# A change to a kernel

A Trainium2 kernel in raw Bass. Each change is traced through the code before it is run; then its result is given, and at the end why.

## The inputs

The reference program's inputs, by name, type and shape:

~~~text
L0_attn_x: float32 [8, 1024, 512]
L0_attn_W_in: float32 [512, 2048]
L0_attn_conv_w: float32 [1024, 1, 4]
L0_attn_conv_b: float32 [1024]
L0_attn_W_x: float32 [1024, 33]
L0_attn_A_log: float32 [1024, 16]
L0_attn_D_param: float32 [1024]
L0_attn_dt_bias: float32 [1024]
L0_attn_W_out: float32 [1024, 512]
L0_ffn_w_gate: float32 [1408, 512]
L0_ffn_w_up: float32 [1408, 512]
L0_ffn_w_down: float32 [512, 1408]
~~~

## The kernel

This version passes the check below. Parts that the changes do not touch are left out, as marked.

~~~python
from contextlib import ExitStack
import concourse.bass as bass
from concourse import mybir
F32 = mybir.dt.float32
F32R = mybir.dt.float32r
I32 = mybir.dt.int32
ALU = mybir.AluOpType
ACT = mybir.ActivationFunctionType
AX = mybir.AxisListType
P = 128
QB = 16
EXPONENT = 0x7F800000
# ... lines 13 to 15 left out
def ident_build(pool, ident, zeroed, ready):
    pool.memset(ident[:, :], 0.0).then_inc(zeroed, 1)
    pool.wait_ge(zeroed, 1)
    pool.affine_select(out=ident[:, :], in_=ident[:, :], compare_op=ALU.not_equal, fill=1.0,
                       base=0, pattern=[[-1, P]], channel_multiplier=1).then_inc(ready, 1)
class Step:
# ... lines 22 to 26 left out
    def plus(self, d):
        return Step(self.q + (self.p + d) // 4, (self.p + d) % 4) if (self.p + d) // 4 else Step(self.q, self.p + d)
    def exists(self, count):
        return not isinstance(self.q, int) or 0 <= 4 * self.q + self.p < count
    def named(self):
        return not isinstance(self.q, int) or self.q >= 0
    def at(self, per, off):
        return self.q * (4 * per) + (self.p * per + off)
    def of_parity(self):
        return self.q * 2 + (self.p // 2 + 1)
class Quant:
# ... lines 38 to 40 left out
    def buffers(self, n, width):
        def turn(ring):
            return ring[n.p % len(ring)]
        top, scale, recip = (turn(self.small)[:, r, 0:width // QB] for r in range(3))
        return top, scale, recip, turn(self.t)[:, 0:width], turn(self.m)[:, 0:width]
    def scales(self, dve, src, width, n):
        top, scale, recip, _, _ = self.buffers(n, width)
        dve.tensor_reduce(top, src.rearrange("p (b k) -> p b k", k=QB), AX.X, ALU.max,
                          apply_absolute_value=True).then_inc(self.vec, 1)
        last = n.plus(-len(self.small))
# ... lines 51 to 58 left out
    def normalise(self, pool, src, width, n):
        _, _, recip, t, _ = self.buffers(n, width)
# ... lines 61 to 63 left out
    def round(self, dve, width, n):
        _, _, _, t, m = self.buffers(n, width)
# ... lines 66 to 74 left out
    def scale_back(self, pool, out, width, n):
        _, scale, _, t, _ = self.buffers(n, width)
# ... lines 77 to 79 left out
def phase_w(nc, ctx, w_gate, w_up, w_down, gu, wd, ident):
    H, I = w_gate.shape[1], w_gate.shape[0]
    NI, NH = I // P, H // P
    def sb(name, shape, dt=F32):
        return ctx.enter_context(nc.sbuf_tensor(name, shape, dt))
    def sem(name):
        return ctx.enter_context(nc.semaphore(name))
# ... lines 87 to 91 left out
    turned = [ctx.enter_context(nc.psum_tensor(f"w_turned{p}", [P, 4, P], F32)) for p in range(2)]
# ... lines 93 to 104 left out
    def _(sp):
        for s, (src, width, _, _) in enumerate(steps):
# ... lines 107 to 110 left out
    def _(pool):
        ident_build(nc.gpsimd, ident, zeroed, ident_ready)
        for s, (_, width, _, _) in enumerate(steps):
# ... lines 114 to 117 left out
    def parts(g):
        s, b, nb = groups[g]
        _, _, dest, col = steps[s]
        return turned[g % 2][:, 0:nb, :], [d[:, b:b + nb, col:col + P] for d in dest]
    @block.vector
    def _(dve):
# ... lines 124 to 136 left out
    def _(act):
# ... lines 138 to 142 left out
    def _(pe):
        pe.wait_ge(ident_ready, 1)
        for g, (s, b, nb) in enumerate(groups):
# ... lines 146 to 148 left out
            for k in range(nb):
                last = nc.tensor.transpose(turned[g % 2][:, k, :], wq[s % 2][:, (b + k) * P:(b + k + 1) * P],
                                           ident[:, :])
            last.then_inc(w_turned, 1)
def phase_a(nc, ctx, x, gu, wd, ident, res, xnt):
    T, H = x.shape
    I = gu[0].shape[2] // 2
    KH, NI = H // P, I // P
    TILES = T // P
    CH = xnt.shape[3] // P
    JS = [(a, min(a + 512, I)) for a in range(0, I, 512)]
    TG = [(a, min(a + 4, NI)) for a in range(0, NI, 4)]
    NJ, NT = len(JS), len(TG)
    def sb(name, shape, dt=F32):
        return ctx.enter_context(nc.sbuf_tensor(name, shape, dt))
    def psum(name, shape):
        return ctx.enter_context(nc.psum_tensor(name, shape, F32))
    def sem(name):
        return ctx.enter_context(nc.semaphore(name))
# ... lines 168 to 170 left out
    half, scrap = sb("half", [P, 1]), sb("scrap", [P, 1])
# ... lines 172 to 214 left out
    def _(sp):
        def part(t):
            ahead, turned, done, due = t.plus(2), t.plus(1), t.plus(-3), t.plus(-1)
# ... lines 218 to 228 left out
            if turned.exists(TILES):
                sp.wait_ge(xnt_copied, turned.at(1, 1))
                c = turned.p * P
                dest = (xnt[turned.q, :, :, c:c + P] if isinstance(turned.q, int) else
# ... lines 233 to 239 left out
    def _(dve):
# ... lines 241 to 257 left out
        def multiply(t, j):
            a, b = JS[j]
            bank = gu_bank(t, j)
# ... lines 261 to 270 left out
        def low_x(t):
            after = t.plus(1)
            dve.wait_ge(xq_hi, after.at(1, 1))
# ... lines 274 to 276 left out
        def part(t):
            after, before, done = t.plus(1), t.plus(-1), t.plus(-3)
            has_h = t.plus(-2).exists(TILES)
            if done.exists(TILES):
                dve.wait_ge(rt_loaded[done.p % 2], done.of_parity() * 16)
                dve.wait_ge(down_done, done.at(1, 1))
                nc.vector.tensor_tensor(rt[done.p % 2][:, :], down[done.p % 2][:, :], rt[done.p % 2][:, :],
                                        ALU.add).then_inc(res_ready, 1)
# ... lines 285 to 308 left out
    def _(pool):
        pool.wait_ge(half_set, 1)
        def part(t):
            after, before = t.plus(1), t.plus(-1)
            if before.exists(TILES):
                q_h.normalise(nc.gpsimd, h[before.p][:, :], I, before)
            if after.exists(TILES):
                pool.wait_ge(ln_vec, after.at(4, 3))
                nc.gpsimd.tensor_tensor(rstd[:, 1:2], rstd[:, 0:1], half[:, :], ALU.pow).then_inc(rstd_ready, 1)
# ... lines 318 to 325 left out
    def _(act):
        def silu(t, j):
            a, b = JS[j]
            bank = gu_bank(t, j)
# ... lines 330 to 332 left out
            nc.scalar.activation(sg[bank][:, 0:b - a], gate[bank][:, 0:b - a], ACT.Silu).then_inc(sg_ready, 1)
        def high_h(t, g):
            a, b = TG[g]
            if g == 0 and t.plus(-3).exists(TILES):
                act.wait_ge(down_done, t.plus(-3).at(1, 1))
            act.wait_ge(h_turned, t.plus(-2).at(NT, g + 1))
            nc.scalar.activation(hqt[0][:, a:b, :], turn[turn_bank(t, g)][:, 0:b - a, :],
                                 ACT.Copy).then_inc(hq_hi, 1)
        def part(t):
            after = t.plus(1)
# ... lines 343 to 352 left out
            if after.exists(TILES):
                if t.exists(TILES):
                    act.wait_ge(xnt_stored, t.at(16, 16))
                act.wait_ge(x_turned, after.at(2, 1))
                nc.scalar.activation(xntb[:, :, :], turn[turn_bank(t, NT)][:, :, :],
                                     ACT.Copy).then_inc(xnt_copied, 1)
            if t.exists(TILES):
                silu(t, 2)
            if after.exists(TILES):
                act.wait_ge(x_turned, after.at(2, 2))
                nc.scalar.activation(xqt[after.p % 2][0][:, :, :], turn[turn_bank(t, NT + 1)][:, :, :],
                                     ACT.Copy).then_inc(xq_hi, 1)
        over_tiles(act, part, 1, 2)
    @block.tensor
    def _(pe):
        def split_product(out, pairs):
            for k, ((left_hi, left_lo), (right_hi, right_lo)) in enumerate(pairs):
                nc.tensor.matmul(out, left_hi, right_hi, start=(k == 0), stop=False)
                nc.tensor.matmul(out, left_hi, right_lo, start=False, stop=False)
                last = nc.tensor.matmul(out, left_lo, right_hi, start=False, stop=(k == len(pairs) - 1))
            return last
        def turn_blocks(bank, src, a, b):
            for k in range(a, b):
                last = nc.tensor.transpose(bank[:, k - a, :], src[:, k * P:(k + 1) * P], ident[:, :])
            return last
        def gate_up(t, j):
            a, b = JS[j]
            bank = gu_bank(t, j)
# ... lines 381 to 384 left out
            for c, out in ((a, gate), (I + a, up)):
                last = split_product(out[bank][:, 0:b - a], [
                    ([xqt[t.p % 2][s][:, k, :] for s in range(2)],
                     [gu[s][:, k, c:c + b - a] for s in range(2)]) for k in range(KH)])
            last.then_inc(gu_done, 1)
        def turn_h(t, g):
# ... lines 391 to 393 left out
            if g == 2:
                pe.wait_ge(hq_lo, two.at(NT, 1))
            elif t.exists(TILES):
                pe.wait_ge((xnt_copied, xq_lo)[g], t.at(1, 1))
            else:
                pe.wait_ge(hq_lo, two.at(NT, g - 1))
            turn_blocks(turn[turn_bank(t, g)], h[two.p], *TG[g]).then_inc(h_turned, 1)
        def turn_x(t, k):
            after, two = t.plus(1), t.plus(-2)
            pe.wait_ge(*((ln_vec, after.at(4, 4)), (qx_pool, after.at(2, 2)))[k])
            if two.exists(TILES):
                pe.wait_ge(hq_lo, two.at(NT, 2 + k))
            elif t.exists(TILES):
                pe.wait_ge((xq_lo, xnt_copied)[k], t.at(1, 1))
            turn_blocks(turn[turn_bank(t, NT + k)], (xn, xq)[k], 0, KH).then_inc(x_turned, 1)
        def part(t):
            after, two = t.plus(1), t.plus(-2)
# ... lines 411 to 425 left out
            if two.exists(TILES):
                if two.plus(-2).exists(TILES):
                    pe.wait_ge(res_ready, two.plus(-2).at(1, 1))
                pe.wait_ge(hq_lo, two.at(NT, NT))
# ... lines 430 to 433 left out
class Chunk:
    def __init__(self, c):
        self.c = c
    def plus(self, d):
        return Chunk(self.c + d) if d else self
    def exists(self, count):
        return not isinstance(self.c, int) or 0 <= self.c < count
    def at(self, per, off):
        return self.c * per + off
def phase_b(nc, ctx, xnt, res, ssm_d, ident, out, W_in, conv_w, conv_b, W_x, A_log, D_param, dt_bias, W_out):
    NC, KH, CL = xnt.shape[0], xnt.shape[2], xnt.shape[3]
    DI, NS = A_log.shape
    D = W_out.shape[1]
    ND, GD, NT, KC = DI // P, 4, CL // P, conv_w.shape[2]
    NR = 2 * NS + 1
    GW = GD * P
    SLOTS = 2 * NS
    assert ND == 2 * GD and NT == 4 and D == CL and GW == 512 and KC == 4
    def sb(name, shape, dt=F32):
        return ctx.enter_context(nc.sbuf_tensor(name, shape, dt))
    def psum(name, shape):
        return ctx.enter_context(nc.psum_tensor(name, shape, F32))
    def sem(name):
        return ctx.enter_context(nc.semaphore(name))
    w_in, w_out = sb("w_in", [P, KH, 2 * DI]), sb("w_out", [P, ND, D])
    w_x_raw = sb("w_x_raw", [P, ND, NR])
# ... lines 460 to 466 stand in the diff
    keep = sb("keep", [P, 2])
    dt = [sb(f"dt{g}", [P, GD, CL]) for g in range(2)]
    u = [sb(f"u{g}", [P, GD, CL]) for g in range(2)]
    acc = [sb(f"acc{g}", [P, NT, GW]) for g in range(2)]
    v = [sb(f"v{p}", [P, GD, CL]) for p in range(2)]
    h = [sb(f"hs{p}", [P, GD, CL]) for p in range(2)]
    b_rep = [sb(f"b_rep{p}", [P, CL]) for p in range(4)]
    dt_rep = sb("dt_rep", [P, CL])
    ssm_sb = sb("ssm_sb", [NR, CL])
    c_now, c_next = sb("c_now", [P, NT, NS]), sb("c_next", [P, NT, NS])
    carry = sb("carry", [P, NS, ND])
# ... lines 478 to 526 stand in the diff
             27: [("store", 0, 2)], 28: [("store", 0, 3)], 31: [("x_z",)]}
# ... lines 528 to 536 stand in the diff
        return c
    def wait(eng, sem_, value):
        if not isinstance(value, int) or value > 0:
            eng.wait_ge(sem_, value)
    def over_chunks(eng, part):
        part(Chunk(-1))
        part(Chunk(0))
        with eng.Fori(1, NC - 2) as c:
            part(Chunk(c))
        part(Chunk(NC - 2))
        part(Chunk(NC - 1))
        part(Chunk(NC))
    def copied_out(c, task):
# ... lines 550 to 559 stand in the diff
    block = ctx.enter_context(nc.Block())
    @block.sync
    def _(sp):
        for dest, src in ((w_in[:, :, :], W_in.rearrange("(k p) n -> p k n", p=P)),
                          (w_out[:, :, :], W_out.rearrange("(k p) n -> p k n", p=P)),
                          (w_x_raw[:, :, :], W_x.rearrange("(k p) n -> p k n", p=P)),
                          (taps[:, :, :], conv_w.rearrange("(k p) o n -> p k (o n)", p=P)),
                          (tap_bias[:, :], conv_b.rearrange("(k p) -> p k", p=P)),
                          (dtb[:, :], dt_bias.rearrange("(k p) -> p k", p=P)),
                          (dpar[:, :], D_param.rearrange("(k p) -> p k", p=P)),
                          (a_neg[:, :, :], A_log.rearrange("(k p) n -> p k n", p=P))):
            sp.dma_start(dest, src, allow_slow_non_contiguous=True).then_inc(weights, 16)
# ... lines 572 to 576 left out
        sp.dma_start(x_in[:, :, :], chunk_of(xnt, Chunk(0))).then_inc(x_in_loaded, 16)
        def load_b(c, k):
# ... lines 579 to 581 left out
            row = NS + k % NS
            sp.dma_start(b_rep[k % 4][:, :], ssm_rows(c, row, row + 1).broadcast_to([P, CL])).then_inc(b_loaded[k % 4], 16)
        def move(c, what, *args):
            o = whose(c, what, *args[:1])
            if what == "x_in":
                o = c.plus(2)
                if o.exists(NC):
                    wait(sp, ip_done, o.at(ND, 0))
                    sp.dma_start(x_in[:, :, :], chunk_of(xnt, o)).then_inc(x_in_loaded, 16)
            elif what == "x_z":
                o = c.plus(1)
                if o.exists(NC):
                    wait(sp, z_done, o.at(8, 0))
                    sp.dma_start(x_z[:, :, :], chunk_of(xnt, o)).then_inc(x_z_loaded, 16)
            elif what == "ssm":
                if o.exists(NC):
                    wait(sp, u_ready, o.at(8, 0))
                    wait(sp, ssm_copied, o.at(1, 1))
                    sp.dma_start(ssm_rows(o, 0, NR), ssm_sb[:, :]).then_inc(ssm_stored, 16)
                    wait(sp, ssm_stored, o.at(16, 16))
                    sp.dma_start(dt_rep[:, :], ssm_rows(o, 2 * NS, NR).broadcast_to([P, CL])).then_inc(dt_rep_loaded, 16)
            elif o.exists(NC):
                g, t = args
# ... lines 605 to 607 left out
                else:
                    wait(sp, added, o.at(8, 4 * g + t + 1))
                    sp.dma_start(token_rows(out if g else res, o, t), rt[t % 2][:, :]).then_inc(rt_stored[t % 2], 16)
        def part(c):
            for k in range(SLOTS):
                for what in SP_AT.get(k, ()):
                    move(c, *what)
                if k + 3 < SLOTS:
                    if c.exists(NC):
                        load_b(c, k + 3)
                elif c.plus(1).exists(NC):
                    load_b(c.plus(1), k + 3 - SLOTS)
        over_chunks(sp, part)
        for p in range(2):
            sp.wait_ge(rt_stored[p], 64 * NC)
    @block.gpsimd
    def _(pool):
        pool.memset(carry[:, :, :], 0.0).then_inc(const_set, 1)
# ... lines 626 to 631 stand in the diff
                if j == 0:
                    wait(pool, b_loaded[k % 4], c.at(128, 16 * (k // 4) + 16))
                if k % NS == 0:
                    wait(pool, u_ready, c.at(8, 4 * g + j + 1))
                wait(pool, scanned, c.at(128, 4 * (k - 2) + j + 1))
                nc.gpsimd.tensor_tensor(v[k % 2][:, j, :], u[g][:, j, :], b_rep[k % 4][:, :], ALU.mult).then_inc(v_ready, 1)
        def extra(c, what, g):
            o = whose(c, what, g)
            if not o.exists(NC):
                return
            if what == "y2":
                wait(pool, z_ready, o.at(2, g + 1))
                wait(pool, summed, o.at(128, 64 * g + 64))
                nc.gpsimd.tensor_tensor(sz[:, :, :], acc[g][:, :, :], sz[:, :, :], ALU.mult).then_inc(y2_ready, 1)
            else:
                for j in range(GD):
# ... lines 648 to 654 stand in the diff
        def part(c):
            for k in range(SLOTS):
                if c.exists(NC):
                    drive(c, k)
                for what in POOL_AT.get(k, ()):
                    extra(c, *what)
        over_chunks(pool, part)
    @block.scalar
    def _(act):
# ... lines 664 to 679 stand in the diff
                    wait(act, ssm_stored, o.at(16, 0))
                    wait(act, ssm_done, o.at(1, 1))
                    nc.scalar.activation(ssm_sb[:, :], mm[bank_of("ssm")][0:NR, :], ACT.Copy).then_inc(ssm_copied, 1)
                else:
                    wait(act, c_set, o.at(1, 0))
                    wait(act, ct_done, o.at(1, 1))
                    nc.scalar.activation(c_next[:, :, :], mm[bank_of("ct")][:, 0:NT * NS].rearrange("p (t s) -> p t s", t=NT),
                                         ACT.Copy).then_inc(ct_copied, 1)
                return
            g = args[0]
            if what == "silu_z":
                wait(act, z_copied, o.at(8, 4 * g + 4))
                nc.scalar.activation(sz[:, :, :], sz[:, :, :], ACT.Silu).then_inc(z_ready, 1)
                return
            t = args[1]
            if what == "z":
# ... lines 696 to 709 stand in the diff
                nc.scalar.activation(dt[g][:, t, :], dt_rep[:, :], ACT.Abs,
                                     bias=dtb[:, GD * g + t:GD * g + t + 1]).then_inc(sp_ops, 1)
            else:
                two = dt[g][:, 2 * t:2 * t + 2, :]
                if what == "exp":
                    wait(act, sp_ops, o.at(16, 8 * g + 2 * t + 2))
                    nc.scalar.activation(two, two, ACT.Exp, scale=-1.0).then_inc(sp_ops, 1)
# ... lines 717 to 731 stand in the diff
        over_chunks(act, part)
    @block.vector
# ... lines 734 to 774 stand in the diff
                return
            if what == "conv":
                conv(o, *args)
            elif what == "relu":
                g, j = args
                if j == 0:
                    wait(dve, v_ready, o.at(128, 64 * g - 64))
                    wait(dve, dt_rep_loaded, o.at(16, 16))
                nc.vector.tensor_scalar(u[g][:, j, :], dt_rep[:, :], dtb[:, GD * g + j:GD * g + j + 1], 0.0,
                                        ALU.add, ALU.max).then_inc(relu_set, 1)
            else:
                g, t = args
                wait(dve, rt_loaded[t % 2], o.at(64, 32 * g + 16 * (t // 2) + 16))
                wait(dve, wo_done, o.at(8, 4 * g + t + 1))
                nc.vector.tensor_tensor(rt[t % 2][:, :], mm[bank_of("wo", g, t)][:, :], rt[t % 2][:, :],
                                        ALU.add).then_inc(added, 1)
        def scan(c, n):
            g, s, j = n // 64, n // 4 % NS, n % 4
            k = n // 4
            if j == 0:
                wait(dve, turned, c.at(128, 4 * (k - 2) + 4))
# ... lines 796 to 802 stand in the diff
            wait(dve, flipped, c.at(1, 1))
            wait(dve, scanned, c.at(128, 4 * k + 4))
            nc.vector.tensor_scalar(carry[:, s, GD * g:GD * g + GD], h[k % 2][:, :, CL - 1], keep[:, 0:1], None,
                                    ALU.mult).then_inc(carried, 1)
# ... lines 807 to 813 stand in the diff
                wait(dve, summed, c.at(128, n - 3))
            wait(dve, turned, c.at(128, n + 1))
            nc.vector.scalar_tensor_tensor(out=acc[g][:, t, :], in0=ht[n % 2][:, :, :].rearrange("p j d -> p (j d)"),
                                           scalar=c_now[:, t, s:s + 1], in1=acc[g][:, t, :],
                                           op0=ALU.mult, op1=ALU.add).then_inc(summed, 1)
        def part(c):
            for n in range(4 * SLOTS):
                before, m = (c, n - 4) if n >= 4 else (c.plus(-1), n + 4 * SLOTS - 4)
                if c.exists(NC):
                    scan(c, n)
                if before.exists(NC):
                    if n % 4 == 0:
                        keep_state(before, m // 4)
                    add_state(before, m)
# ... lines 828 to 834 stand in the diff
                for what in DVE_AT.get(n, ()):
                    extra(c, *what)
        over_chunks(dve, part)
# ... lines 838 to 915 stand in the diff
            wait(pe, summed, c.at(128, n - 1))
            for j in range(GD):
# ... lines 918 to 938 stand in the diff
    I = w_gate.shape[0]
    CL = 512
    res = nc.dram_tensor("res_d", [T, H], F32, kind="Internal").ap()
    xnt = nc.dram_tensor("xnt_d", [T // CL, P, H // P, CL], F32, kind="Internal").ap()
    ssm = nc.dram_tensor("ssm_d", [T // CL, 2 * A_log.shape[1] + 1, CL], F32, kind="Internal").ap()
    with ExitStack() as whole:
        ident = whole.enter_context(nc.sbuf_tensor("ident", [P, P], F32))
        with ExitStack() as ffn:
            gu = [ffn.enter_context(nc.sbuf_tensor(f"gu{s}", [P, H // P, 2 * I], F32R)) for s in range(2)]
            wd = [ffn.enter_context(nc.sbuf_tensor(f"wd{s}", [P, I // P, H], F32R)) for s in range(2)]
            with ExitStack() as ctx:
                phase_w(nc, ctx, w_gate, w_up, w_down, gu, wd, ident)
            with ExitStack() as ctx:
                phase_a(nc, ctx, x, gu, wd, ident, res, xnt)
        with ExitStack() as ctx:
            phase_b(nc, ctx, xnt, res, ssm, ident, out, W_in, conv_w, conv_b, W_x, A_log, D_param, dt_bias, W_out)
_INS = ['L0_attn_x', 'L0_attn_W_in', 'L0_attn_conv_w', 'L0_attn_conv_b', 'L0_attn_W_x', 'L0_attn_A_log',
        'L0_attn_D_param', 'L0_attn_dt_bias', 'L0_attn_W_out', 'L0_ffn_w_gate', 'L0_ffn_w_up', 'L0_ffn_w_down']
def kernel(**inputs):
# ... lines 958 to 961 left out
    arrays, args = {}, []
    for name in _INS:
        a = np.ascontiguousarray(inputs[name])
        arrays[f"in_{name}"] = a
        args.append(nc.dram_tensor(f"in_{name}", a.shape, mybir.dt.from_np(a.dtype), kind="ExternalInput").ap())
    shape = inputs['L0_attn_x'].shape
    out = nc.dram_tensor("out_0", shape, F32, kind="ExternalOutput").ap()
    args[0] = args[0].rearrange("b l d -> (b l) d")
    program(nc, *args, out.rearrange("b l d -> (b l) d"))
    r = run_bass_kernel_spmd(nc, [arrays], core_ids=[0])
    return r.results[0]["out_0"]
~~~

## The check

Each version is built for the chip and then run in the instruction-level simulator with its race detector on. The run must end, and the outputs must be finite and agree with the reference within bounds. A version can fail by a data race, a semaphore race, a deadlock, NaN or inf, wrong values, a read of memory that it has not written, or a refusal by the build. The simulator fills memory that was never written with NaN and refuses most reads of bytes that still belong to an earlier tile. The race detector takes semaphore waits and drains, with what follows from them, as order. Queue order serves between TensorE's matmuls and transposes, except in the row-tile case below; on another engine it does not order a compute instruction's write after an earlier compute instruction's read, whatever the distance. It also counts as data races, when nothing orders them, two engines on one PSUM bank and 32-partition quadrant, reads included; two matmuls from different row tiles of one tiling mode into one bank and quadrant; and two Pool instructions in which different Q7 cores both read or both write the same 16 partitions, the cores being counted from each operand's start partition. A wait on an engine's compute instruction covers its earlier compute instructions. Most reads of SBUF or PSUM bytes last written under another tensor's name are refused, padding included.

## Change 1, to the kernel above

~~~diff
--- before.py
+++ after.py
@@ -460,7 +460,9 @@
     w_x = sb("w_x", [P, ND, NR])
     taps, tap_bias, dtb, dpar = sb("taps", [P, ND, KC]), sb("tap_bias", [P, ND]), sb("dtb", [P, ND]), sb("dpar", [P, ND])
     a_neg = sb("a_neg", [P, ND, NS])
-    diag = sb("diag", [P, ND, P])
+    tap_diag = [sb(f"tap_diag{p}", [P, KC - 1, P]) for p in range(2)]
+    xb = [sb(f"xb{p}", [P, KC - 1 + CL]) for p in range(2)]
+    xs = [sb(f"xs{p}", [P, CL]) for p in range(2)]
     x_in, x_z = sb("x_in", [P, KH, CL]), sb("x_z", [P, KH, CL])
     xc = sb("xc", [P, ND, CL])
     halo = sb("halo", [P, ND, KC - 1])
@@ -478,49 +480,63 @@
     sz = sb("sz", [P, NT, GW])
     yt = [sb(f"yt{p}", [P, GD, P]) for p in range(2)]
     rt = [sb(f"rtb{p}", [P, D]) for p in range(2)]
-    decay = [psum(f"decay{p}", [P, CL]) for p in range(2)]
+    decay = [psum(f"decay{p}", [P, CL]) for p in range(4)]
     ht = [psum(f"ht{p}", [P, GD, P]) for p in range(2)]
     mm = [psum(f"mm{p}", [P, 512]) for p in range(2)]
-    tr = [psum(f"tr{p}", [P, GD, P]) for p in range(2)]
-    weights, const_set, a_exp, diag_set = sem("weights"), sem("const_set"), sem("a_exp"), sem("diag_set")
+    weights, const_set, a_exp, w_set = sem("weights"), sem("const_set"), sem("a_exp"), sem("w_set")
     x_in_loaded, x_z_loaded = sem("x_in_loaded"), sem("x_z_loaded")
-    ip_done, conv_ops, xc_ready = sem("ip_done"), sem("conv_ops"), sem("xc_ready")
+    ip_done, ip_copied, tap_set, cv_done = sem("ip_done"), sem("ip_copied"), sem("tap_set"), sem("cv_done")
+    conv_ops, xc_ready = sem("conv_ops"), sem("xc_ready")
     ssm_done, ssm_copied, ssm_stored, dt_rep_loaded = (sem(s) for s in ("ssm_done", "ssm_copied", "ssm_stored", "dt_rep_loaded"))
     ct_done, ct_copied, c_set, flipped = sem("ct_done"), sem("ct_copied"), sem("c_set"), sem("flipped")
     sp_ops, relu_set, dt_ready, u_ready = sem("sp_ops"), sem("relu_set"), sem("dt_ready"), sem("u_ready")
-    xd_done, acc_set = sem("xd_done"), sem("acc_set")
+    xs_ready, xd_done, acc_set = sem("xs_ready"), sem("xd_done"), sem("acc_set")
     z_done, z_copied, z_ready, y2_ready = sem("z_done"), sem("z_copied"), sem("z_ready"), sem("y2_ready")
     yt_done, yt_copied, wo_done, added = sem("yt_done"), sem("yt_copied"), sem("wo_done"), sem("added")
     rt_loaded, rt_stored = ([sem(f"{s}{p}") for p in range(2)] for s in ("rtb_loaded", "rtb_stored"))
     b_loaded = [sem(f"b_loaded{p}") for p in range(4)]
     v_ready, decay_ready, scanned, turned, summed, carried = (
         sem(s) for s in ("v_ready", "decay_ready", "scanned", "turned", "summed", "carried"))
-    MM = [(0, "ip", 0), (4, "ip", 1), (11, "ip", 2), (16, "wo", 1, 0), (20, "xd", 1, 0), (21, "wo", 1, 1),
-          (26, "xd", 1, 1), (27, "ip", 3), (32, "xd", 1, 2), (33, "wo", 1, 2), (37, "xd", 1, 3),
-          (38, "wo", 1, 3), (42, "ip", 4), (46, "ip", 5), (50, "ip", 6), (54, "ip", 7),
-          (58, "z", 0, 0), (62, "z", 0, 1), (66, "z", 0, 2), (70, "z", 0, 3), (78, "ssm",),
-          (89, "wo", 0, 0), (93, "ct",), (94, "wo", 0, 1), (99, "xd", 0, 0), (101, "wo", 0, 2),
-          (105, "xd", 0, 1), (106, "wo", 0, 3), (110, "xd", 0, 2), (111, "z", 1, 0), (115, "xd", 0, 3),
-          (116, "z", 1, 1), (120, "z", 1, 2), (124, "z", 1, 3)]
-    TR = [(10, 1, 0), (15, 1, 1), (25, 1, 2), (31, 1, 3), (86, 0, 0), (88, 0, 1), (98, 0, 2), (100, 0, 3)]
-    assert len(MM) % 2 == 0 and len(TR) % 2 == 0
-    ACT_AT = {1: [("z", 1, 3)], 2: [("silu_z", 1)], 5: [("abs", 1, 0)], 6: [("abs", 1, 1)], 7: [("abs", 1, 2)],
-              8: [("abs", 1, 3)], 10: [("exp", 1, 0)], 12: [("yt", 1, 0)], 13: [("exp", 1, 1)], 15: [("ln", 1, 0)],
-              17: [("yt", 1, 1)], 18: [("ln", 1, 1)], 22: [("xd", 1, 0)], 27: [("yt", 1, 2)], 28: [("xd", 1, 1)],
-              33: [("yt", 1, 3)], 34: [("xd", 1, 2)], 39: [("xd", 1, 3)], 63: [("z", 0, 0)], 67: [("z", 0, 1)],
-              71: [("z", 0, 2)], 75: [("z", 0, 3)], 76: [("silu_xc",), ("silu_z", 0)], 87: [("ssm",)],
-              88: [("yt", 0, 0)], 90: [("yt", 0, 1)], 95: [("ct",)], 97: [("abs", 0, 0)], 98: [("abs", 0, 1)],
-              99: [("abs", 0, 2)], 100: [("abs", 0, 3), ("yt", 0, 2)], 101: [("xd", 0, 0)], 102: [("yt", 0, 3)],
-              103: [("exp", 0, 0)], 106: [("exp", 0, 1)], 107: [("xd", 0, 1)], 108: [("ln", 0, 0)],
-              110: [("ln", 0, 1)], 112: [("xd", 0, 2)], 116: [("z", 1, 0)], 117: [("xd", 0, 3)],
-              121: [("z", 1, 1)], 125: [("z", 1, 2)]}
-    DVE_AT = {4: [("conv", 0)], 5: [("relu", 1, 0)], 6: [("relu", 1, 1)], 7: [("relu", 1, 2)],
-              8: [("conv", 1), ("relu", 1, 3)], 15: [("conv", 2)], 20: [("add", 1, 0)], 25: [("add", 1, 1)],
-              31: [("conv", 3)], 37: [("add", 1, 2)], 42: [("add", 1, 3)], 46: [("conv", 4)], 50: [("conv", 5)],
-              54: [("conv", 6)], 58: [("conv", 7)], 93: [("add", 0, 0)], 97: [("relu", 0, 0)],
-              98: [("add", 0, 1), ("relu", 0, 1)], 99: [("relu", 0, 2)], 100: [("relu", 0, 3)],
-              105: [("add", 0, 2)], 110: [("add", 0, 3)]}
-    POOL_AT = {1: [("y2", 1)], 5: [("du", 1)], 20: [("y2", 0)], 28: [("du", 0)]}
+    MM = [(0, "ip", 0), (4, "ip", 1), (7, "cv", 0), (10, "yt", 1, 0), (11, "ip", 2), (14, "cv", 1), (17, "yt", 1, 1),
+          (17, "wo", 1, 0), (21, "ip", 3), (24, "cv", 2), (27, "wo", 1, 1), (30, "yt", 1, 2), (31, "cv", 3),
+          (34, "xd", 1, 0), (35, "ip", 4), (38, "yt", 1, 3), (39, "wo", 1, 2), (42, "xd", 1, 1), (43, "ip", 5),
+          (47, "wo", 1, 3), (50, "xd", 1, 2), (51, "xd", 1, 3), (52, "cv", 4), (54, "ip", 6), (58, "cv", 5),
+          (60, "ip", 7), (64, "cv", 6), (66, "z", 0, 0), (70, "cv", 7), (72, "z", 0, 1), (76, "z", 0, 2),
+          (79, "z", 0, 3), (83, "ssm"), (89, "yt", 0, 0), (90, "yt", 0, 1), (91, "wo", 0, 0), (95, "ct"),
+          (95, "wo", 0, 1), (99, "yt", 0, 2), (100, "xd", 0, 0), (101, "wo", 0, 2), (104, "yt", 0, 3),
+          (105, "xd", 0, 1), (106, "wo", 0, 3), (109, "xd", 0, 2), (110, "z", 1, 0), (113, "z", 1, 1),
+          (117, "xd", 0, 3), (118, "z", 1, 2), (121, "z", 1, 3)]
+    UNITS = {"ip": KH, "cv": KC - 1, "z": KH, "wo": GD, "ssm": ND, "xd": 1, "yt": 1, "ct": 1}
+    units_at = [[] for _ in range(4 * SLOTS)]
+    place, room = 0, 1
+    for i, part_ in enumerate(MM):
+        for unit in range(UNITS[part_[1]]):
+            while room == 0 or place < part_[0]:
+                place += 1
+                room = (7 * (place + 1)) // 6 - (7 * place) // 6
+            units_at[place].append((i, unit))
+            room -= 1
+    assert len(MM) % 2 == 0 and room >= 0
+    ACT_AT = {0: [("taps", 0)], 2: [("taps", 1), ("silu_z", 1)], 5: [("ip", 0), ("abs", 1, 0)], 6: [("abs", 1, 1)],
+              7: [("abs", 1, 2)], 8: [("ip", 1), ("abs", 1, 3)], 10: [("exp", 1, 0)], 11: [("taps", 2)],
+              12: [("yt", 1, 0)], 13: [("exp", 1, 1)], 15: [("ip", 2)], 17: [("ln", 1, 0), ("ln", 1, 1)],
+              19: [("yt", 1, 1)], 21: [("taps", 3)], 25: [("ip", 3)], 29: [("xs", 1, 0)], 31: [("xs", 1, 1)],
+              32: [("yt", 1, 2)], 35: [("taps", 4)], 36: [("xd", 1, 0)], 37: [("silu_xc", 0)], 39: [("ip", 4)],
+              40: [("yt", 1, 3), ("xs", 1, 2)], 43: [("taps", 5)], 44: [("xd", 1, 1), ("xs", 1, 3)], 48: [("ip", 5)],
+              52: [("xd", 1, 2)], 53: [("xd", 1, 3)], 54: [("taps", 6)], 59: [("ip", 6)], 60: [("taps", 7)],
+              65: [("ip", 7)], 71: [("z", 0, 0)], 76: [("silu_xc", 1)], 77: [("z", 0, 1)], 80: [("z", 0, 2)],
+              84: [("z", 0, 3)], 85: [("silu_z", 0)], 91: [("ssm",), ("yt", 0, 0)], 92: [("yt", 0, 1)],
+              94: [("abs", 0, 0)], 95: [("abs", 0, 1)], 96: [("xs", 0, 0), ("abs", 0, 2)],
+              97: [("ct",), ("abs", 0, 3)], 98: [("xs", 0, 1)], 99: [("exp", 0, 0)], 101: [("yt", 0, 2)],
+              102: [("xd", 0, 0), ("exp", 0, 1)], 105: [("xs", 0, 2), ("ln", 0, 0), ("ln", 0, 1)],
+              106: [("yt", 0, 3)], 107: [("xd", 0, 1)], 110: [("xs", 0, 3)], 111: [("xd", 0, 2)], 115: [("z", 1, 0)],
+              118: [("z", 1, 1)], 119: [("xd", 0, 3)], 122: [("z", 1, 2)], 126: [("z", 1, 3)]}
+    DVE_AT = {5: [("relu", 1, 0)], 6: [("relu", 1, 1)], 7: [("relu", 1, 2)], 8: [("relu", 1, 3)], 10: [("conv", 0)],
+              17: [("conv", 1)], 21: [("add", 1, 0)], 27: [("conv", 2)], 30: [("add", 1, 1)], 34: [("conv", 3)],
+              42: [("add", 1, 2)], 50: [("add", 1, 3)], 54: [("conv", 4)], 60: [("conv", 5)], 66: [("conv", 6)],
+              72: [("conv", 7)], 94: [("relu", 0, 0)], 95: [("add", 0, 0), ("relu", 0, 1)], 96: [("relu", 0, 2)],
+              97: [("relu", 0, 3)], 99: [("add", 0, 1)], 104: [("add", 0, 2)], 109: [("add", 0, 3)]}
+    POOL_AT = {1: [("y2", 1)], 5: [("du", 1)], 21: [("y2", 0)], 28: [("du", 0)]}
     SP_AT = {2: [("load", 1, 0), ("load", 1, 1)], 5: [("store", 1, 0)], 6: [("store", 1, 1), ("load", 1, 2), ("load", 1, 3)],
              9: [("store", 1, 2)], 11: [("store", 1, 3)], 17: [("x_in",)], 20: [("load", 0, 0), ("load", 0, 1)],
              22: [("ssm",)], 23: [("store", 0, 0)], 25: [("store", 0, 1), ("load", 0, 2), ("load", 0, 3)],
@@ -528,9 +544,9 @@
     def bank_of(*task):
         return next(n for n, m in enumerate(MM) if m[1:] == task) % 2
     def whose(c, what, g=None):
-        if what in ("ip", "conv", "ssm", "ct", "silu_xc"):
+        if what in ("ip", "taps", "cv", "conv", "ssm", "ct", "silu_xc"):
             return c.plus(1)
-        if what in ("abs", "exp", "ln", "relu", "du", "xd"):
+        if what in ("abs", "exp", "ln", "relu", "du", "xs", "xd"):
             return c if g == 1 else c.plus(1)
         if what in ("wo", "yt", "y2", "silu_z", "add", "load", "store"):
             return c.plus(-1) if g == 1 else c
@@ -550,10 +566,12 @@
         what, args = task[1], task[2:]
         o = whose(c, what, args[0] if args else None)
         if what == "ip":
-            return o, conv_ops, o.at(8 * ND, 8 * args[0] + 8)
+            return o, ip_copied, o.at(ND, args[0] + 1)
+        if what == "cv":
+            return o, conv_ops, o.at(3 * ND, 3 * args[0] + 1)
         if what in ("ssm", "ct"):
             return o, (ssm_copied if what == "ssm" else ct_copied), o.at(1, 1)
-        return o, {"wo": added, "xd": acc_set, "z": z_copied}[what], o.at(8, 4 * args[0] + args[1] + 1)
+        return o, {"yt": yt_copied, "wo": added, "xd": acc_set, "z": z_copied}[what], o.at(8, 4 * args[0] + args[1] + 1)
     def token_rows(dram, c, t):
         start = c.at(CL, t * P)
         return dram[start:start + P, :] if isinstance(start, int) else dram[bass.ds(start, P), :]
@@ -626,6 +644,7 @@
         pool.memset(halo[:, :, :], 0.0).then_inc(const_set, 1)
         pool.memset(keep[:, 0:1], 0.0).then_inc(const_set, 1)
         pool.memset(keep[:, 1:2], 1.0).then_inc(const_set, 1)
+        pool.memset(xb[0][:, 0:KC - 1], 0.0).then_inc(const_set, 1)
         def drive(c, k):
             g = k // NS
             for j in range(GD):
@@ -648,7 +667,7 @@
                     wait(pool, sp_ops, o.at(16, 8 * g + 7 + j // 2))
                     wait(pool, relu_set, o.at(8, 4 * g + j + 1))
                     nc.gpsimd.tensor_tensor(dt[g][:, j, :], dt[g][:, j, :], u[g][:, j, :], ALU.add).then_inc(dt_ready, 1)
-                wait(pool, xc_ready, o.at(2, g + 1))
+                wait(pool, xc_ready, o.at(ND, GD * g + GD))
                 for j in range(GD):
                     wait(pool, dt_ready, o.at(8, 4 * g + j + 1))
                     nc.gpsimd.tensor_tensor(u[g][:, j, :], dt[g][:, j, :], xc[:, GD * g + j, :], ALU.mult).then_inc(u_ready, 1)
@@ -664,16 +683,26 @@
         act.wait_ge(weights, 128)
         nc.scalar.activation(a_neg[:, :, :], a_neg[:, :, :], ACT.Exp).then_inc(a_exp, 1)
         def extra(c, what, *args):
-            if what == "z" and args == (1, 3):
-                c = c.plus(-1)
-            o = whose(c, what, *args[:1])
+            o = whose(c, what, *(args[:1] if what not in ("ip", "taps", "silu_xc") else ()))
             if not o.exists(NC):
                 return
+            if what == "taps":
+                i = args[0]
+                wait(act, cv_done, o.at(ND, i - 1))
+                for k in range(KC - 1):
+                    nc.scalar.activation(tap_diag[i % 2][:, k, :], ident[:, :], ACT.Copy,
+                                         scale=taps[:, i, k:k + 1]).then_inc(tap_set, 1)
+                return
+            if what == "ip":
+                i = args[0]
+                wait(act, conv_ops, o.at(3 * ND, 3 * i - 4))
+                wait(act, ip_done, o.at(ND, i + 1))
+                nc.scalar.activation(xb[i % 2][:, KC - 1:], mm[bank_of("ip", i)][:, :], ACT.Copy).then_inc(ip_copied, 1)
+                return
             if what == "silu_xc":
-                for g in range(2):
-                    wait(act, conv_ops, o.at(8 * ND, 8 * GD * (g + 1)))
-                    half = xc[:, GD * g:GD * g + GD, :]
-                    nc.scalar.activation(half, half, ACT.Silu).then_inc(xc_ready, 1)
+                for i in range(GD * args[0], GD * args[0] + GD):
+                    wait(act, conv_ops, o.at(3 * ND, 3 * i + 1))
+                    nc.scalar.activation(xc[:, i, :], xc[:, i, :], ACT.Silu, bias=tap_bias[:, i:i + 1]).then_inc(xc_ready, 1)
                 return
             if what in ("ssm", "ct"):
                 if what == "ssm":
@@ -696,14 +725,22 @@
                 wait(act, yt_done, o.at(8, 4 * g))
                 wait(act, z_done, o.at(8, 4 * g + t + 1))
                 nc.scalar.activation(sz[:, t, :], mm[bank_of("z", g, t)][:, :], ACT.Copy).then_inc(z_copied, 1)
+            elif what == "xs":
+                i = GD * g + t
+                wait(act, xc_ready, o.at(ND, i + 1))
+                wait(act, xd_done, o.at(ND, i - 1))
+                nc.scalar.activation(xs[t % 2][:, :], xc[:, i, :], ACT.Copy, scale=dpar[:, i:i + 1]).then_inc(xs_ready, 1)
             elif what == "xd":
                 wait(act, y2_ready, o.at(2, g - 1))
                 wait(act, xd_done, o.at(8, 4 * g + t + 1))
-                nc.scalar.activation(acc[g][:, t, :], mm[bank_of("xd", g, t)][:, :], ACT.Copy).then_inc(acc_set, 1)
+                nc.scalar.activation(acc[g][:, :, t * P:(t + 1) * P],
+                                     mm[bank_of("xd", g, t)][:, :].rearrange("p (t d) -> p t d", t=NT),
+                                     ACT.Copy).then_inc(acc_set, 1)
             elif what == "yt":
                 wait(act, wo_done, o.at(8, 4 * g + t - 1))
                 wait(act, yt_done, o.at(8, 4 * g + t + 1))
-                nc.scalar.activation(yt[t % 2][:, :, :], tr[t % 2][:, :, :], ACT.Copy).then_inc(yt_copied, 1)
+                nc.scalar.activation(yt[t % 2][:, :, :], mm[bank_of("yt", g, t)][:, :].rearrange("p (j d) -> p j d", j=GD),
+                                     ACT.Copy).then_inc(yt_copied, 1)
             elif what == "abs":
                 wait(act, decay_ready, o.at(128, 64 * g - 64))
                 wait(act, dt_rep_loaded, o.at(16, 16))
@@ -717,15 +754,15 @@
                 else:
                     wait(act, sp_ops, o.at(16, 8 * g + 5 + t))
                     nc.scalar.activation(two, two, ACT.Ln, bias=1.0).then_inc(sp_ops, 1)
-        act.wait_ge(diag_set, 1)
+        act.wait_ge(w_set, 1)
         def part(c):
             for n in range(4 * SLOTS):
                 if c.exists(NC):
                     g, s, j = n // 64, n // 4 % NS, n % 4
                     if s == 0:
                         wait(act, dt_ready, c.at(8, 4 * g + j + 1))
-                    wait(act, scanned, c.at(128, n - 1))
-                    nc.scalar.activation(decay[n % 2][:, :], dt[g][:, j, :], ACT.Exp,
+                    wait(act, scanned, c.at(128, n - 3))
+                    nc.scalar.activation(decay[n % 4][:, :], dt[g][:, j, :], ACT.Exp,
                                          scale=a_neg[:, GD * g + j, s:s + 1]).then_inc(decay_ready, 1)
                 for what in ACT_AT.get(n, ()):
                     extra(c, *what)
@@ -734,41 +771,25 @@
     def _(dve):
         dve.wait_ge(weights, 128)
         dve.wait_ge(a_exp, 1)
-        nc.vector.tensor_scalar(a_neg[:, :, :], a_neg[:, :, :], -1.0, None, ALU.mult).then_inc(diag_set, 1)
+        nc.vector.tensor_scalar(a_neg[:, :, :], a_neg[:, :, :], -1.0, None, ALU.mult).then_inc(w_set, 1)
         for a, b in ((0, NS), (NS, 0), (2 * NS, 2 * NS)):
             n = NS if a < 2 * NS else 1
-            nc.vector.tensor_copy(w_x[:, :, a:a + n], w_x_raw[:, :, b:b + n]).then_inc(diag_set, 1)
-        for i in range(ND):
-            nc.vector.tensor_scalar(diag[:, i, :], ident[:, :], dpar[:, i:i + 1], None, ALU.mult).then_inc(diag_set, 1)
-        dve.wait_ge(const_set, 4)
+            nc.vector.tensor_copy(w_x[:, :, a:a + n], w_x_raw[:, :, b:b + n]).then_inc(w_set, 1)
+        dve.wait_ge(const_set, 5)
         def conv(o, i):
-            x, y = mm[bank_of("ip", i)], xc[:, i, :]
-            base = 8 * i
-            def tap(n, dest, src, k):
-                nc.vector.scalar_tensor_tensor(out=dest, in0=src, scalar=taps[:, i, k:k + 1], in1=dest,
-                                               op0=ALU.mult, op1=ALU.add).then_inc(conv_ops, 1)
+            x, after = xb[i % 2], (i + 1) % ND
             if i % GD == 0:
                 g = i // GD
                 wait(dve, u_ready, o.at(8, 4 * g - 4))
-                wait(dve, xd_done, o.at(8, 4 * g - 4))
+                wait(dve, xs_ready, o.at(8, 4 * g - 4))
                 wait(dve, ssm_done, o.at(1, 0))
-            wait(dve, ip_done, o.at(ND, i + 1))
-            nc.vector.tensor_scalar(y, x[:, :], taps[:, i, KC - 1:KC], tap_bias[:, i:i + 1],
-                                    ALU.mult, ALU.add).then_inc(conv_ops, 1)
-            wait(dve, conv_ops, o.at(8 * ND, base + 1))
-            tap(2, y[:, 1:], x[:, 0:CL - 1], 2)
-            tap(3, y[:, 0:1], halo[:, i, 2:3], 2)
-            wait(dve, conv_ops, o.at(8 * ND, base + 2))
-            tap(4, y[:, 2:], x[:, 0:CL - 2], 1)
-            wait(dve, conv_ops, o.at(8 * ND, base + 3))
-            tap(5, y[:, 0:2], halo[:, i, 1:3], 1)
-            wait(dve, conv_ops, o.at(8 * ND, base + 4))
-            tap(6, y[:, 3:], x[:, 0:CL - 3], 0)
-            wait(dve, conv_ops, o.at(8 * ND, base + 5))
-            tap(7, y[:, 0:3], halo[:, i, :], 0)
-            wait(dve, conv_ops, o.at(8 * ND, base + 7))
+            wait(dve, cv_done, o.at(ND, i + 1))
+            nc.vector.scalar_tensor_tensor(out=xc[:, i, :], in0=x[:, KC - 1:], scalar=taps[:, i, KC - 1:KC],
+                                           in1=mm[bank_of("cv", i)][:, :], op0=ALU.mult, op1=ALU.add).then_inc(conv_ops, 1)
             wait(dve, flipped, o.at(1, 0))
-            nc.vector.tensor_scalar(halo[:, i, :], x[:, CL - 3:CL], keep[:, 1:2], None, ALU.mult).then_inc(conv_ops, 1)
+            nc.vector.tensor_scalar(halo[:, i, :], x[:, CL:], keep[:, 1:2], None, ALU.mult).then_inc(conv_ops, 1)
+            wait(dve, conv_ops, o.at(3 * ND, 3 * i - 16) if i < ND - 1 else o.at(3 * ND, 2))
+            nc.vector.tensor_copy(xb[after % 2][:, 0:KC - 1], halo[:, after, :]).then_inc(conv_ops, 1)
         def extra(c, what, *args):
             o = whose(c, what, *(args[:1] if what != "conv" else ()))
             if not o.exists(NC):
@@ -796,7 +817,7 @@
                 wait(dve, carried, c.at(32, min(k - 32, k - 2) + 1))
             wait(dve, v_ready, c.at(128, n + 1))
             wait(dve, decay_ready, c.at(128, n + 1))
-            nc.vector.tensor_tensor_scan(h[k % 2][:, j, :], decay[n % 2][:, :], v[k % 2][:, j, :],
+            nc.vector.tensor_tensor_scan(h[k % 2][:, j, :], decay[n % 4][:, :], v[k % 2][:, j, :],
                                          carry[:, s, GD * g + j:GD * g + j + 1], ALU.mult, ALU.add).then_inc(scanned, 1)
         def keep_state(c, k):
             g, s = k // NS, k % NS
@@ -807,7 +828,7 @@
         def add_state(c, n):
             g, s, t = n // 64, n // 4 % NS, n % 4
             if s == 0:
-                wait(dve, acc_set, c.at(8, 4 * g + t + 1))
+                wait(dve, acc_set, c.at(8, 4 * g + 4))
                 if g == 0 and t == 0:
                     wait(dve, c_set, c.at(1, 1))
             else:
@@ -828,7 +849,7 @@
                 if n == 3 and c.exists(NC):
                     wait(dve, carried, c.at(32, 0))
                     wait(dve, summed, c.at(128, 0))
-                    wait(dve, conv_ops, c.at(8 * ND, 8 * ND))
+                    wait(dve, conv_ops, c.at(3 * ND, 3 * ND))
                     nc.vector.tensor_scalar(keep[:, :], keep[:, :], -1.0, 1.0, ALU.mult, ALU.add).then_inc(flipped, 1)
                     wait(dve, ct_copied, c.at(1, 1))
                     nc.vector.tensor_copy(c_now[:, :, :], c_next[:, :, :]).then_inc(c_set, 1)
@@ -838,78 +859,71 @@
     @block.tensor
     def _(pe):
         pe.wait_ge(weights, 128)
-        pe.wait_ge(diag_set, 4 + ND)
-        tasks = {m[0]: (n, m) for n, m in enumerate(MM)}
-        turns = {m[0]: (n, m) for n, m in enumerate(TR)}
-        def products(c, n, task):
+        pe.wait_ge(w_set, 4)
+        pe.wait_ge(const_set, 5)
+        def products(c, n, unit):
+            task = MM[n]
             what, args = task[1], task[2:]
-            o = whose(c, what, *(args[:1] if what != "ip" else ()))
+            o = whose(c, what, *(args[:1] if what not in ("ip", "cv") else ()))
             if not o.exists(NC):
                 return
-            for back in range(n - 2, n - 2 - 2 * len(MM), -2):
-                owner, sem_, value = copied_out(c if back >= 0 else c.plus(-1), MM[back % len(MM)])
-                if back < -len(MM):
-                    break
-                if owner.exists(NC):
-                    wait(pe, sem_, value)
-                    break
-            bank = mm[n % 2]
+            if unit == 0:
+                for back in (n - 2, n - 2 - len(MM)):
+                    owner, sem_, value = copied_out(c if back >= 0 else c.plus(-1), MM[back % len(MM)])
+                    if back >= -len(MM) and owner.exists(NC):
+                        wait(pe, sem_, value)
+                        break
+            bank, first, last = mm[n % 2], unit == 0, unit == UNITS[what] - 1
             if what == "ip":
-                i = args[0]
-                wait(pe, x_in_loaded, o.at(16, 16))
-                for k in range(KH):
-                    last = nc.tensor.matmul(bank[:, :], w_in[:, k, i * P:(i + 1) * P], x_in[:, k, :],
-                                            start=(k == 0), stop=(k == KH - 1))
-                    if k < KH - 1:
-                        yield
-                last.then_inc(ip_done, 1)
+                i, k = args[0], unit
+                if first:
+                    wait(pe, x_in_loaded, o.at(16, 16))
+                made, done = nc.tensor.matmul(bank[:, :], w_in[:, k, i * P:(i + 1) * P], x_in[:, k, :],
+                                              start=first, stop=last), ip_done
+            elif what == "cv":
+                i, k = args[0], unit
+                if first:
+                    wait(pe, tap_set, o.at(3 * ND, 3 * i + 3))
+                    wait(pe, ip_copied, o.at(ND, i + 1))
+                    wait(pe, conv_ops, o.at(3 * ND, 3 * i))
+                made, done = nc.tensor.matmul(bank[:, :], tap_diag[i % 2][:, k, :], xb[i % 2][:, k:k + CL],
+                                              start=first, stop=last), cv_done
             elif what == "z":
-                g, t = args
-                wait(pe, x_z_loaded, o.at(16, 16))
-                for k in range(KH):
-                    last = nc.tensor.matmul(bank[:, :], x_z[:, k, t * P:(t + 1) * P],
-                                            w_in[:, k, DI + g * GW:DI + (g + 1) * GW],
-                                            start=(k == 0), stop=(k == KH - 1))
-                    if k < KH - 1:
-                        yield
-                last.then_inc(z_done, 1)
+                (g, t), k = args, unit
+                if first:
+                    wait(pe, x_z_loaded, o.at(16, 16))
+                made, done = nc.tensor.matmul(bank[:, :], x_z[:, k, t * P:(t + 1) * P],
+                                              w_in[:, k, DI + g * GW:DI + (g + 1) * GW],
+                                              start=first, stop=last), z_done
             elif what == "ssm":
-                for i in range(ND):
-                    wait(pe, xc_ready, o.at(2, i // GD + 1))
-                    last = nc.tensor.matmul(bank[0:NR, :], w_x[:, i, :], xc[:, i, :], start=(i == 0), stop=(i == ND - 1))
-                    if i < ND - 1:
-                        yield
-                last.then_inc(ssm_done, 1)
+                wait(pe, xc_ready, o.at(ND, unit + 1))
+                made, done = nc.tensor.matmul(bank[0:NR, :], w_x[:, unit, :], xc[:, unit, :],
+                                              start=first, stop=last), ssm_done
             elif what == "ct":
                 wait(pe, ssm_copied, o.at(1, 1))
                 for t in range(NT):
-                    last = nc.tensor.matmul(bank[:, t * NS:(t + 1) * NS], ssm_sb[0:NS, t * P:(t + 1) * P],
-                                            ident[0:NS, 0:NS], start=True, stop=True)
-                last.then_inc(ct_done, 1)
+                    made, done = nc.tensor.matmul(bank[:, t * NS:(t + 1) * NS], ssm_sb[0:NS, t * P:(t + 1) * P],
+                                                  ident[0:NS, 0:NS], start=True, stop=True), ct_done
             elif what == "xd":
+                g, j = args
+                wait(pe, xs_ready, o.at(ND, GD * g + j + 1))
+                for t in range(NT):
+                    made, done = nc.tensor.transpose(bank[:, t * P:(t + 1) * P], xs[j % 2][:, t * P:(t + 1) * P],
+                                                     ident[:, :]), xd_done
+            elif what == "yt":
                 g, t = args
-                wait(pe, xc_ready, o.at(2, g + 1))
-                for j in range(GD):
-                    last = nc.tensor.matmul(bank[:, j * P:(j + 1) * P], xc[:, GD * g + j, t * P:(t + 1) * P],
-                                            diag[:, GD * g + j, :], start=True, stop=True)
-                last.then_inc(xd_done, 1)
-            else:
-                g, t = args
-                wait(pe, yt_copied, o.at(8, 4 * g + t + 1))
-                for j in range(GD):
-                    last = nc.tensor.matmul(bank[:, :], yt[t % 2][:, j, :], w_out[:, GD * g + j, :],
-                                            start=(j == 0), stop=(j == GD - 1))
-                    if j < GD - 1:
-                        yield
-                last.then_inc(wo_done, 1)
-        def turn_y(c, g, t):
-            o = whose(c, "yt", g)
-            if o.exists(NC):
-                wait(pe, yt_copied, o.at(8, 4 * g + t - 1))
                 wait(pe, y2_ready, o.at(2, g + 1))
                 for j in range(GD):
-                    last = nc.tensor.transpose(tr[t % 2][:, j, :], sz[:, t, j * P:(j + 1) * P], ident[:, :])
-                last.then_inc(yt_done, 1)
+                    made, done = nc.tensor.transpose(bank[:, j * P:(j + 1) * P], sz[:, t, j * P:(j + 1) * P],
+                                                     ident[:, :]), yt_done
+            else:
+                (g, t), j = args, unit
+                if first:
+                    wait(pe, yt_copied, o.at(8, 4 * g + t + 1))
+                made, done = nc.tensor.matmul(bank[:, :], yt[t % 2][:, j, :], w_out[:, GD * g + j, :],
+                                              start=first, stop=last), wo_done
+            if last:
+                made.then_inc(done, 1)
         def turn_states(c, n):
             k, t = n // 4, n % 4
             wait(pe, scanned, c.at(128, 4 * k + 4))
@@ -918,21 +932,12 @@
                 last = nc.tensor.transpose(ht[n % 2][:, j, :], h[k % 2][:, j, t * P:(t + 1) * P], ident[:, :])
             last.then_inc(turned, 1)
         def part(c):
-            running = None
             for n in range(4 * SLOTS):
                 before, m = (c, n - 4) if n >= 4 else (c.plus(-1), n + 4 * SLOTS - 4)
                 if before.exists(NC):
                     turn_states(before, m)
-                if n in turns:
-                    turn_y(c, *turns[n][1][1:])
-                if n in tasks:
-                    for _ in running or ():
-                        pass
-                    running = products(c, *tasks[n])
-                if running is not None:
-                    next(running, None)
-            for _ in running or ():
-                pass
+                for i, unit in units_at[n]:
+                    products(c, i, unit)
         over_chunks(pe, part)
 def program(nc, x, W_in, conv_w, conv_b, W_x, A_log, D_param, dt_bias, W_out, w_gate, w_up, w_down, out):
     T, H = x.shape
~~~

### Trace

1. Hunks in diff order.
 - Tensors: `diag` goes; `tap_diag` (2), `xb` (2) and `xs` (2) arrive.
 - PSUM: `decay` grows to 4 banks, `tr` goes, and `ht` and `mm` stay.
 - Semaphores: `w_set`, `ip_copied`, `tap_set`, `cv_done` and `xs_ready` are new.
 - Tables: `MM` is rewritten with `cv` and `yt` as tasks; `UNITS` and `units_at` are new; `ACT_AT`, `DVE_AT` and `POOL_AT` move.
 - `whose` and `copied_out` are extended.
 - Pool: a memset of `xb[0]` columns 0:3, and new `xc_ready` counts.
 - ACT: `taps`, `ip`, per-block `silu_xc`, `xs`, and a rearranged `xd` and `yt`; `decay[n % 4]`.
 - DVE: `conv` becomes one fused op plus halo copies; `add_state` waits for all four `acc_set`.
 - PE: `products` is issued by unit, and its bank-reuse search is shortened.

2. PSUM space: decay 4, ht 2, mm 2, each 2 KiB, give 8 banks. All 8 exist, so it fits exactly.

3. SBUF space, with KH=4 (taking H equal to D=512), ND=8, NS=16, CL=512, in bytes per partition.
 - w_in 32768, w_out 16384, w_x_raw and w_x 2112, taps and the three vectors 224, a_neg 512: 52000.
 - tap_diag 3072, xb 4120, xs 4096: 63288.
 - x_in and x_z 16384, xc 16384, halo and keep 104: 96160.
 - dt, u, acc, v and h at 16384 each: 178080.
 - b_rep 8192, dt_rep 2048, ssm_sb 2048, c_now and c_next 512, carry 512: 191392.
 - sz 8192, yt 4096, rt 4096, ident 512: 208288.
 The Trainium skill's SBUF page gives about 208 KiB usable. That leaves about 4,500 B, ample for rounding of some 45 tensors.

4. Unit placement: the units are ip 32, cv 24, z 32, wo 32, ssm 8, xd 8, yt 8, ct 1, in all 145. The `room` rule gives 7*128//6 = 149. From place 83 on there are 49 units against about 52 places' worth, so the tail stays inside 128. Index error: none expected.

5. Do the first `xb` reads find written bytes? `cv` 0 reads `xb[0][:, 0:3]` from the Pool memset, and PE waits `const_set` 5. Columns 3: come from ACT `ip` 0, covered by `ip_copied` 1. `xb[1][:, 0:3]` comes from `tensor_copy` in conv(0), third op, and `cv` 1 waits `conv_ops` 3. The halo was set by memset, and DVE waits `const_set` 5. Written under the right names.

6. Does the prologue start, at c=-1, o=0? ACT issues taps 0, taps 1, ip 0 (`ip_done` 1), ip 1, taps 2 (`cv_done` 1), ip 2 (`conv_ops` 2, `ip_done` 3). PE issues ip 0, ip 1, cv 0 (`tap_set` 3, `ip_copied` 1). DVE conv(0) waits `cv_done` 1; its `flipped` wait has value 0 and is skipped; it raises `conv_ops` to 3. PE ip 2 waits `conv_ops` 1, then cv 1 waits `tap_set` 6, `ip_copied` 2, `conv_ops` 3. No cycle up to here.

7. Operand legality. The fused DVE op takes `in0` from SBUF `xb` and `in1` from PSUM `mm`, one PSUM input. The scan reads `decay` in PSUM and `v` in SBUF, also one. The Pool ops touch only SBUF. The `xd` and `yt` outputs are fp32 transposes, 512 columns in one bank. Legal.

8. Bank reuse. The old search walked back by two across the cycle until it found an owner that exists. The new one is `for back in (n - 2, n - 2 - len(MM))`, only two candidates, with `if back >= -len(MM) and owner.exists(NC)`. Question: what if the task at n-2 does not exist in this chunk, yet the one at n-4 does?
 The indices needed: 0 ip0, 1 ip1, 2 cv0, 3 yt(1,0), 4 ip2, 5 cv1, 6 yt(1,1), 7 wo(1,0), 8 ip3, 9 cv2, 10 wo(1,1), 12 cv3, 14 ip4, 16 wo(1,2), 18 ip5, 20 xd(1,2), 22 cv4. The list has 50 entries, so index parity is the bank.
 At c=-1, `yt` and `wo` with g=1 belong to `c.plus(-1)` = -2, and `xd` with g=1 belongs to -1. None of them exist.

9. Prologue, task by task.
 - n=2 (cv0): back 0 is ip0 and exists; waits `ip_copied` 1. Covered.
 - n=4 (ip2): back 2 is cv0; waits `conv_ops` 1. Covered.
 - n=5 (cv1): back 3 is yt, absent; back -47 is absent too. The last user of bank 1 is ip1, and cv1's own `ip_copied` 2 covers its copy-out.
 - n=8 (ip3): back 6 is yt(1,1), owner -2, absent. Back -44 is the same task one part earlier, owner -3, absent. No wait is emitted. The last user of `mm[0]` is ip2, whose copy-out is ACT's `activation(xb[0][:, KC - 1:], mm[0])`, raising `ip_copied` to 3.

10. Could another line order ip3 after that copy? ip3's own wait is `x_in_loaded` 16, long met. PE's last wait before it is in cv1: `tap_set` 6, `ip_copied` 2, `conv_ops` 3. Taps 0 and 1 make `tap_set` 6, both before ip 2 on ACT. `ip_copied` 2 is ACT's ip 1. `conv_ops` 3 is DVE's conv(0), which depends on `cv_done` 1 only. `turn_states` is skipped at c=-1. The first PE wait that asks for `ip_copied` 3 is in cv2, index 9, after ip3. So nothing orders ACT's read of `mm[0]` before PE's `start=True` write of ip3. The same bank and all quadrants are touched by two engines.

11. Is it only a formal gap? ACT reaches `ip` 2 after `ip_done` 3, while PE needs only cv1's three matmuls before ip3. The copy may finish in time on many schedules, but timing is not an order for the detector.

12. Remaining places, briefly.
 - n=9 (cv2): its own `conv_ops` 6 covers cv1's evacuation at 4.
 - n=12 (cv3): its own `ip_copied` 4 covers ip3.
 - n=18 (ip5): back 16 is absent, the last user is ip4, and `ip_copied` 5 is not awaited: the same hole.
 - n=22 (cv4): back 20 is absent, the last user is ip5, and its own wait is only `ip_copied` 5, not 6: again.
 - Part 0 has owners -1 for `yt` and `wo` g=1, so ip3 there repeats it.
 In the steady parts the n-2 owner exists and the search is sound.

13. Weighing: space, legality and first writes close. The earliest fault met is in the prologue: PE's ip3 write to `mm[0]` against ACT's copy of ip2 from it, with no wait on any path. It is present on every schedule as a missing order, and comes before any deadlock or value check later in the kernel. The forecast is a data race on a PSUM bank.

Verdict before the run: it fails with a data race (chance of passing: 4 in 100).

### Result

The version failed with a data race.

~~~text
PsumBankConflict: PSUM bank conflict (core 0): Activation READ(mm0) and the earlier PE WRITE(mm0) both use PSUM bank 6, partitions 0-31, and nothing orders them: the earlier instruction is PE instruction #8090 and engine Activation is only synchronized with PE instructions through #8083.
Prior Instruction I-13806 :  PE Matmult out=[dt.float32@mm0_set:[[512, 128], [1, 512]]] in=[dt.float32@x_in_set+1536:[[2048, 128], [1, 512]], dt.float32@w_in_set+6528:[[8192, 128], [1, 128]]] start_tensor_calc=False stop_tensor_calc=True tile_size=(128, 128) tile_position=(0, 0)  update:S[ip_done]++1
Current Instruction I-7010 : ACT Activation wait:S[ip_done]>=3 out=[dt.float32@xb0_set+3:[[515, 128], [1, 512]]] in=[dt.float32@mm0_set:[[512, 128], [1, 512]], 0, 1, 0] func=ActivationFunctionType.Copy  update:S[ip_copied]++1
~~~

## Trying a fix

Step 10 found it: the refused pair is ACT's `ip` 2 copy of `mm0`, which waits `ip_done` 3, and a PE matmul into `mm0` with start False, stop True, evidently the last unit of ip3. Step 12's ip5 and cv4 share the two-candidate search.

~~~diff
--- before.py
+++ after.py
@@ -869,5 +869,5 @@
                 return
             if unit == 0:
-                for back in (n - 2, n - 2 - len(MM)):
+                for back in range(n - 2, -len(MM) - 1, -2):
                     owner, sem_, value = copied_out(c if back >= 0 else c.plus(-1), MM[back % len(MM)])
                     if back >= -len(MM) and owner.exists(NC):
~~~

The search now walks every same-parity task back through one whole part, so ip3 waits `ip_copied` 3, ip5 waits 5 and cv4 waits 6. ACT issues those copies without needing the waiting task, so no cycle arises. Where the n-2 owner exists, nothing changes. The recounted placements and waits show no other fault. The risk is one hidden behind the first, in later parts or in left-out lines. Chance of passing: 82 in 100.

The patched version passed the check.

The run confirms that the patched search closes the reported pair. It does not show ip5 or cv4 apart from ip3, and the patched version was not run on a chip. The patch cures the fault and undoes no other part of the change. Where tasks are absent it gives up only the overlap of PE's write with a copy-out still reading the bank.

## Why change 1 failed

The deciding rule is the check's and that of the Trainium skill's PSUM page: two engines on one bank and quadrant need an order. Before the change, the search walked on past absent owners to the last real user. By that page a chip may raise `PSUM_COLLISION` and return wrong data, and ip3 may overwrite ip2 before its copy. Whether they meet there depends on timing, not run.

The trace in hindsight. Steps 8 to 10 decided it. Step 12 holds a false statement: "Part 0 has owners -1 for `yt` and `wo` g=1, so ip3 there repeats it". No bank-reuse wait is emitted there, but at place 21 `turn_states` first waits `scanned` 20. Those scans need `decay_ready` 20, and ACT issues that decay after `ip` 2 at its place 15, so the copy is ordered. Step 12's holes at ip5 (`ip_copied` 5) and cv4 (`ip_copied` 6) in the prologue hold on recount. The patched version closes both by walking to indices 14 and 18; they were not reported separately. Step 12 also left out holes of the same search. In the prologue `ssm` (index 32) asks only for `xc_ready` 1 before it writes `mm[0]`, although DVE's read of cv7 there raises `conv_ops` to 22. In part 0, ip0 has no wait for ACT's copy of `xd(0,2)`, which raises `acc_set` to 3. In the last part, where `ip` and `cv` are absent, `yt(1,2)` and `wo(1,2)` do not wait for `added`, nor `yt(1,3)` for the copy of `yt(1,2)`. The longer walk reaches the last user in each of these. Its run, which differs only in this loop, also settles the space, legality and first-write doubts for the check.

To carry over. When a bank-reuse search over a task list is shortened, run it in the first and last parts, where whole groups of tasks are absent, and check that it still reaches the last task that really used the bank, or that another wait orders that task's copy-out.
